# Splitting the VectorE mask preparation for the next batch into four steps spread over the probability loop of the switch body

A Trainium2 kernel in raw Bass, reviewed for correctness before it was run.

## The reference

~~~python
import numpy as np
import jax
import jax.numpy as jnp
def _softmax(x, axis=-1):
    return jax.nn.softmax(x, axis=axis)
def _gelu(x):
    return jax.nn.gelu(x, approximate=True)
def _silu(x):
    return jax.nn.silu(x)
def _sigmoid(x):
    return jax.nn.sigmoid(x)
def _layernorm(x, axis=-1, eps=1e-05):
    m = jnp.mean(x, axis=axis, keepdims=True)
    v = jnp.var(x, axis=axis, keepdims=True)
    return (x - m) / jnp.sqrt(v + eps)
def _scatter_add(tgt, idx, src, axis=0):
    return tgt.at[idx].add(src)
def _segment_sum(src, seg, n):
    return jax.ops.segment_sum(src, seg, n)
kernel_name = 'mk_xattn_seq_d1_seqx_r2_34e14f'
def setup_inputs(seed: int=0):
    np.random.seed(seed)
    _w = jnp.asarray
    def _rec_inputs():
        import jax
        import jax.numpy as jnp
        _rk = jax.random.key(seed)
        x = -0.0003929 + 0.9999 * jax.random.normal(jax.random.fold_in(_rk, 1), (8, 512, 1024), jnp.float32)
        _lenS = 512 - jax.random.randint(jax.random.fold_in(_rk, 7), (8,), 0, max(1, 512 // 4) + 1, jnp.int32)
        _lenS2 = 512 - jax.random.randint(jax.random.fold_in(_rk, 8), (8,), 0, max(1, 512 // 4) + 1, jnp.int32)
        _ctx_2048P = jax.random.normal(jax.random.fold_in(_rk, 11), (8, 16, 1024), jnp.float32)
        _ctx_2048c = jax.random.dirichlet(jax.random.fold_in(_rk, 511), 0.3 * jnp.ones((16,), jnp.float32), (8, 512))
        _ctx_2048t = jnp.einsum('bsk,bkd->bsd', _ctx_2048c, _ctx_2048P)
        _ctx_2048t = _ctx_2048t * jax.lax.rsqrt(jnp.mean(jnp.square(_ctx_2048t)) + 1e-12) * 0.953939
        ctx_2048 = -8.57375e-05 + 0.999917 * (_ctx_2048t + 0.3 * jax.random.normal(jax.random.fold_in(_rk, 611), (8, 512, 1024), jnp.float32))
        _validS = jnp.arange(512)[None, :] < _lenS[:, None]
        _validS2 = jnp.arange(512)[None, :] < _lenS2[:, None]
        _causal = jnp.tril(jnp.ones((512, 512), dtype=bool))
        mask_BxS2_bf1 = jnp.ones((8, 512), dtype=bool)
        return (x, ctx_2048, mask_BxS2_bf1)
    x, ctx_2048, mask_BxS2_bf1 = _rec_inputs()
    def _L0_xattn_setup():
        import jax, jax.numpy as jnp
        import numpy as np
        HIDDEN = 1024
        HEADS = 16
        HEAD_DIM = HIDDEN // HEADS
        LN_EPS = 1e-05
        GATE_INIT = 0.5
        def _layer_norm(x, gamma, beta):
            mu = jnp.mean(x, axis=-1, keepdims=True)
            var = jnp.mean(jnp.square(x - mu), axis=-1, keepdims=True)
            return (x - mu) * jax.lax.rsqrt(var + LN_EPS) * gamma + beta
        key = jax.random.key(seed)
        ks = jax.random.split(key, 8)
        B, T_TEXT, T_AUDIO = (4, 1024, 750)
        s = 0.02
        return {'hidden_states': jax.random.normal(ks[0], (B, T_TEXT, HIDDEN), jnp.float32), 'audio_kv': jax.random.normal(ks[1], (B, T_AUDIO, HIDDEN), jnp.float32), 'audio_attention_mask': jnp.ones((B, T_AUDIO), dtype=bool), 'Wq': jax.random.normal(ks[2], (HIDDEN, HIDDEN), jnp.float32) * s, 'Wk': jax.random.normal(ks[3], (HIDDEN, HIDDEN), jnp.float32) * s, 'Wv': jax.random.normal(ks[4], (HIDDEN, HIDDEN), jnp.float32) * s, 'Wo': jax.random.normal(ks[5], (HIDDEN, HIDDEN), jnp.float32) * s, 'ln_gamma': jnp.ones((HIDDEN,), jnp.float32), 'ln_beta': jnp.zeros((HIDDEN,), jnp.float32), 'gate': jnp.array([GATE_INIT], jnp.float32)}
    _L0_xattn_all = _L0_xattn_setup()
    _L0_xattn_in = {k: v for k, v in _L0_xattn_all.items() if k in ('Wq', 'Wk', 'Wv', 'Wo', 'ln_gamma', 'ln_beta', 'gate')}
    del _L0_xattn_all
    return {'x': x, 'ctx_2048': ctx_2048, 'mask_BxS2_bf1': mask_BxS2_bf1, 'L0_xattn_Wq': _L0_xattn_in['Wq'], 'L0_xattn_Wk': _L0_xattn_in['Wk'], 'L0_xattn_Wv': _L0_xattn_in['Wv'], 'L0_xattn_Wo': _L0_xattn_in['Wo'], 'L0_xattn_ln_gamma': _L0_xattn_in['ln_gamma'], 'L0_xattn_ln_beta': _L0_xattn_in['ln_beta'], 'L0_xattn_gate': _L0_xattn_in['gate']}
def reference(x, ctx_2048, mask_BxS2_bf1, L0_xattn_Wq, L0_xattn_Wk, L0_xattn_Wv, L0_xattn_Wo, L0_xattn_ln_gamma, L0_xattn_ln_beta, L0_xattn_gate):
    import jax
    import jax.numpy as jnp
    def _L0_xattn_ref(hidden_states, audio_kv, audio_attention_mask, Wq, Wk, Wv, Wo, ln_gamma, ln_beta, gate):
        import jax, jax.numpy as jnp
        import numpy as np
        HIDDEN = 1024
        HEADS = 16
        HEAD_DIM = HIDDEN // HEADS
        LN_EPS = 1e-05
        GATE_INIT = 0.5
        def _layer_norm(x, gamma, beta):
            mu = jnp.mean(x, axis=-1, keepdims=True)
            var = jnp.mean(jnp.square(x - mu), axis=-1, keepdims=True)
            return (x - mu) * jax.lax.rsqrt(var + LN_EPS) * gamma + beta
        B, Tt, D = hidden_states.shape
        Ta = audio_kv.shape[1]
        scale = HEAD_DIM ** (-0.5)
        a = _layer_norm(audio_kv, ln_gamma, ln_beta)
        Q = (hidden_states @ Wq.T).reshape(B, Tt, HEADS, HEAD_DIM).transpose(0, 2, 1, 3)
        K = (a @ Wk.T).reshape(B, Ta, HEADS, HEAD_DIM).transpose(0, 2, 1, 3)
        V = (a @ Wv.T).reshape(B, Ta, HEADS, HEAD_DIM).transpose(0, 2, 1, 3)
        scores = jnp.einsum('bhtd,bhsd->bhts', Q, K) * scale
        mask = audio_attention_mask[:, None, None, :]
        scores = jnp.where(mask, scores, jnp.float32(-jnp.inf))
        attn = jax.nn.softmax(scores, axis=-1)
        out = jnp.einsum('bhts,bhsd->bhtd', attn, V)
        out = out.transpose(0, 2, 1, 3).reshape(B, Tt, D)
        out = out @ Wo.T
        return hidden_states + jnp.tanh(gate) * out
    x = _L0_xattn_ref(x, ctx_2048, mask_BxS2_bf1, L0_xattn_Wq, L0_xattn_Wk, L0_xattn_Wv, L0_xattn_Wo, L0_xattn_ln_gamma, L0_xattn_ln_beta, L0_xattn_gate)
    return x
_drawn_inputs = setup_inputs
def setup_inputs(seed=0):
    import zlib
    import numpy as np
    out = dict(_drawn_inputs(seed))
    spreads = {'L0_xattn_ln_gamma': (1.0, 0.6), 'L0_xattn_ln_beta': (0.0, 0.428)}
    factors = {'L0_xattn_Wq': 4.139, 'L0_xattn_Wk': 4.16}
    for name, (base, spread) in spreads.items():
        noise = np.random.default_rng([zlib.crc32(name.encode()), seed]).standard_normal(out[name].shape)
        drawn = base * np.exp(spread * noise) if base else spread * noise
        out[name] = jnp.asarray(drawn.astype(out[name].dtype))
    for name, factor in factors.items():
        out[name] = (out[name] * factor).astype(out[name].dtype)
    return out
~~~

## The kernel before

This version passed the check below.

~~~python
from contextlib import ExitStack
import numpy as np
import concourse.bass as bass
from concourse import mybir
F32 = mybir.dt.float32
F32R = mybir.dt.float32r
U8 = mybir.dt.uint8
ACT = mybir.ActivationFunctionType
ALU = mybir.AluOpType
P = 128
B, T, D = 8, 512, 1024
HD = 64
KT = D // P
PAIRS = D // P
TB = T // P
UNITS = 2 * TB
BY_V = KT // 2
SCALE = HD ** -0.5
EPS = 1e-5
BIG = 3.0e38
MASKED = -1.0e30
WQ, WK, WV, WO = range(4)
LAST = B * PAIRS - 1
FILL_S = (0, 4, 4, 4, 4, 4, 5, 5)
FILL_T = (4, 2, 2, 2, 2, 2, 2, 2)
FILL_GAP = (4, 12)
FILL_O = (1, 1, 1, 1, 1, 1, 2, 0)
assert sum(FILL_S) + sum(FILL_T) + sum(FILL_GAP) + sum(FILL_O) == 3 * 3 * KT
def xattn_kernel(nc, xT, ctx, mask, wts, gamma, beta, gate, yT):
    es = ExitStack()
    with es:
        def sb(name, shape, dt=F32):
            return es.enter_context(nc.sbuf_tensor(name, shape, dt))
        def bank(name):
            return es.enter_context(nc.psum_tensor(name, [P, T], F32))
        def sem(name):
            return es.enter_context(nc.semaphore(name))
        xy = sb("xy", [P, 2, KT, T])
        cx = sb("cx", [P, TB, D])
        x_hi, x_lo = sb("x_hi", [P, KT, T], F32R), sb("x_lo", [P, KT, T], F32R)
        a_hi, a_lo = sb("a_hi", [P, KT, T], F32R), sb("a_lo", [P, KT, T], F32R)
        w_raw = sb("w_raw", [P, 2, D])
        w_hi, w_lo = sb("w_hi", [P, 4, D], F32R), sb("w_lo", [P, 4, D], F32R)
        q_st = sb("q_st", [P, 2, T], F32R)
        k_st = sb("k_st", [P, 2, 2, T], F32R)
        vt = sb("vt", [P, T])
        v_st = sb("v_st", [P, TB, 4, HD], F32R)
        prob = sb("prob", [P, UNITS, T])
        pt_hi, pt_lo = sb("pt_hi", [P, 2, T], F32R), sb("pt_lo", [P, 2, T], F32R)
        o_tmp, o32 = sb("o_tmp", [P, T]), sb("o32", [P, T])
        o_hi, o_lo = sb("o_hi", [P, T], F32R), sb("o_lo", [P, T], F32R)
        mask_u8 = sb("mask_u8", [P, T], U8)
        mask_add = sb("mask_add", [P, T])
        best, some, some_inv = sb("best", [P, 1]), sb("some", [P, 1]), sb("some_inv", [P, 1])
        tg_b = sb("tg_b", [P, 1])
        ident = sb("ident", [P, P])
        nmax, rsum, rinv = sb("nmax", [P, UNITS]), sb("rsum", [P, UNITS]), sb("rinv", [P, UNITS])
        bn = sb("bn", [P, TB, 2, 6])
        mv = sb("mv", [P, TB, 2])
        nmean, vpe, rstd, nhalf = (sb(n, [P, TB]) for n in ("nmean", "vpe", "rstd", "nhalf"))
        gam, bet = sb("gam", [P, KT]), sb("bet", [P, KT])
        gate_in, tg = sb("gate_in", [P, 1]), sb("tg", [P, 1])
        so = [bank("so0"), bank("so1")]
        pt = [bank("pt0"), bank("pt1")]
        pv = [bank("pv0"), bank("pv1")]
        po = so + pv
        pj = [bank("pj0"), bank("pj1")]
        const_ld, x_ld, ctx_ld, mask_ld = sem("const_ld"), sem("x_ld"), sem("ctx_ld"), sem("mask_ld")
        x_first, ctx_first = ([sem(f"{n}_first{i}") for i in range(4)] for n in ("x", "ctx"))
        w_ld = [sem("w_ld0"), sem("w_ld1")]
        y_st, kx_done = sem("y_st"), sem("kx_done")
        so_read = sem("so_read")
        pl_done = sem("pl_done")
        rinv_done, ql_done, kl_done, vl_done = sem("rinv_done"), sem("ql_done"), sem("kl_done"), sem("vl_done")
        oadd_done, ol_done = sem("oadd_done"), sem("ol_done")
        mask_done, factor_done = sem("mask_done"), sem("factor_done")
        bn_done, stat_done = sem("bn_done"), sem("stat_done")
        xlv_done, alv_done = sem("xlv_done"), sem("alv_done")
        tg_done, exp_done, vt_done, vh_done = sem("tg_done"), sem("exp_done"), sem("vt_done"), sem("vh_done")
        qh_done, kh_done, ph_done = sem("qh_done"), sem("kh_done"), sem("ph_done")
        otmp_done, oh_done, whi_done = sem("otmp_done"), sem("oh_done"), sem("whi_done")
        xh_done, at_done, ah_done = sem("xh_done"), sem("at_done"), sem("ah_done")
        ident_done, nhalf_done, scale_done, wlo_done = (
            sem("ident_done"), sem("nhalf_done"), sem("scale_done"), sem("wlo_done"))
        rstd_done, z_done, xlp_done, alp_done = sem("rstd_done"), sem("z_done"), sem("xlp_done"), sem("alp_done")
        s_done, vtr_done, t_done, pv_done, op_done = (
            sem("s_done"), sem("vtr_done"), sem("t_done"), sem("pv_done"), sem("op_done"))
        q_done, k_done, v_done, ct_done = sem("q_done"), sem("k_done"), sem("v_done"), sem("ct_done")
        def f32(ap):
            return ap.bitcast(F32)
        def at(i):
            return cx[:, :, i * P:(i + 1) * P]
        def blocks(ap):
            return ap.rearrange("p (s t) -> p s t", s=TB)
        lo_half, hi_half = slice(0, HD), slice(HD, P)
        def w_number(kind, k):
            return 4 * k + {WV: 5, WO: 6, WQ: 7, WK: 8}[kind]
        def w_slot(kind):
            return 1 if kind in (WV, WQ) else 0
        def w_loaded(kind, k):
            return 16 * (2 * k + {WV: 3, WQ: 4, WO: 4, WK: 5}[kind])
        block = es.enter_context(nc.Block())
        def run_loops(eng, body):
            with eng.Fori(0, B - 1) as b:
                with eng.Fori(0, PAIRS - 2) as j:
                    body(b * PAIRS + j, b, j, "plain")
                body(b * PAIRS + (PAIRS - 2), b, PAIRS - 2, "prepare")
                body(b * PAIRS + (PAIRS - 1), b, PAIRS - 1, "switch")
            with eng.Fori(0, PAIRS - 2) as j:
                body(j + (B - 1) * PAIRS, B - 1, j, "plain")
            body(LAST - 1, B - 1, PAIRS - 2, "plain")
            body(LAST, B - 1, PAIRS - 1, "last")
        @block.sync
        def _(sp):
            def load_w(kind, j, k):
                m, s = w_number(kind, k), w_slot(kind)
                sp.wait_ge(wlo_done, m - 1)
                sp.nop(nofuse=True)
                sp.dma_start(w_raw[:, s], wts[kind][bass.ds(j, 1)].rearrange("a p n -> p (a n)")).then_inc(w_ld[s], 16)
            def load_mask(b):
                sp.dma_start(mask_u8[:], mask[bass.ds(b, 1), :].to_broadcast((P, T))).then_inc(mask_ld, 16)
            sp.sem_inc(y_st, 16)
            sp.dma_start(w_raw[:, 0], wts[WQ][0]).then_inc(w_ld[0], 16)
            for s in range(TB):
                sp.dma_start(cx[:, s], ctx[0, s * P:(s + 1) * P]).then_inc(ctx_first[s], 16)
            sp.dma_start(gam[:], gamma).then_inc(const_ld, 16)
            sp.dma_start(bet[:], beta).then_inc(const_ld, 16)
            sp.dma_start(gate_in[:], gate.to_broadcast((P, 1))).then_inc(const_ld, 16)
            load_mask(0)
            for c in range(4):
                sp.dma_start(xy[:, 0, 2 * c:2 * c + 2].rearrange("p k t -> p (k t)"),
                             xT[0, :, c * 2 * T:(c + 1) * 2 * T]).then_inc(x_first[c], 16)
            sp.dma_start(w_raw[:, 1], wts[WK][0]).then_inc(w_ld[1], 16)
            for m, (kind, j) in enumerate([(WV, 0), (WQ, 1), (WK, 1)], 2):
                sp.wait_ge(wlo_done, m - 1)
                sp.dma_start(w_raw[:, m % 2], wts[kind][j]).then_inc(w_ld[m % 2], 16)
            def load_quarter(b, i):
                sp.wait_ge(y_st, b * 16 + 16)
                sp.wait_ge(alv_done, b * BY_V + BY_V)
                sp.wait_ge(alp_done, b * BY_V + BY_V)
                sp.nop(nofuse=True)
                sp.dma_start(xy[:, bass.ds((b + 1) % 2, 1), bass.ds(2 * i, 2)].rearrange("p a k t -> p (a k t)"),
                             xT[bass.ds(b + 1, 1), :, bass.ds(i * 2 * T, 2 * T)].rearrange("a p n -> p (a n)")
                             ).then_inc(x_ld, 16)
                sp.dma_start(cx[:, bass.ds(i, 1)].rearrange("p a d -> p (a d)"),
                             ctx[bass.ds(b + 1, 1), bass.ds(i * P, P)].rearrange("a p d -> p (a d)")
                             ).then_inc(ctx_ld, 16)
            def next_mask(b):
                sp.wait_ge(mask_done, b * 4 + 4)
                sp.nop(nofuse=True)
                load_mask(b + 1)
            def first_weights(j, k):
                load_w(WV, (j + 1) % PAIRS if isinstance(j, int) else j + 1, k)
                load_w(WO, j, k)
            def second_weights(j, k):
                load_w(WQ, (j + 2) % PAIRS if isinstance(j, int) else j + 2, k)
                load_w(WK, (j + 2) % PAIRS if isinstance(j, int) else j + 2, k)
                swap_k(k)
            def swap_k(k):
                sp.wait_ge(kl_done, k * 2 + 4)
                for h, (src, dst) in enumerate(((lo_half, hi_half), (hi_half, lo_half))):
                    for order in range(2):
                        sp.dma_start(f32(k_st[dst, h, order]), f32(k_st[src, h, 1 - order])).then_inc(kx_done, 16)
            def store_y(b):
                sp.wait_ge(so_read, (b + 1) * (16 * PAIRS) + 4)
                sp.nop(nofuse=True)
                sp.dma_start(yT[bass.ds(b, 1)].rearrange("a p n -> p (a n)"),
                             xy[:, bass.ds(b % 2, 1)].rearrange("p a k t -> p (a k t)")).then_inc(y_st, 16)
            def weights(j, k):
                first_weights(j, k)
                second_weights(j, k)
            def batch(b, first=False):
                k = b * PAIRS
                first_weights(0, k)
                if not first:
                    store_y(b - 1)
                second_weights(0, k)
                next_mask(b)
                with sp.Fori(1, 5) as j:
                    weights(j, j + k)
                    load_quarter(b, j - 1)
                for j in range(5, PAIRS):
                    weights(j, k + j)
            swap_k(-1)
            batch(0, first=True)
            with sp.Fori(1, B - 1) as b:
                batch(b)
            first_weights(0, LAST + 1 - PAIRS)
            store_y(B - 2)
            second_weights(0, LAST + 1 - PAIRS)
            with sp.Fori(1, PAIRS - 2) as j:
                weights(j, j + (B - 1) * PAIRS)
            weights(PAIRS - 2, LAST - 1)
            load_w(WO, PAIRS - 1, LAST)
            for n in range(KT):
                sp.wait_ge(so_read, B * (16 * PAIRS) + 4 - KT + n + 1)
                sp.dma_start(yT[B - 1, :, n * T:(n + 1) * T], xy[:, (B - 1) % 2, n]).then_inc(y_st, 16)
            sp.wait_ge(y_st, 16 * B + 16 * KT)
        @block.tensor
        def _(pe):
            def scores(k, u):
                h, t = divmod(u, TB)
                if u == 0:
                    pe.wait_ge(ql_done, k * 2 + 2)
                    pe.wait_ge(kx_done, k * 64 + 64)
                pe.wait_ge(so_read, k * 16 + (u + 1 if u < 2 else u + 3))
                for order in range(2):
                    mm = pe.matmul(so[u % 2][:], q_st[:, h, t * P:(t + 1) * P], k_st[:, h, order],
                                   start=order == 0, stop=order == 1)
                mm.then_inc(s_done, 1)
            def turn_v(k):
                pe.wait_ge(vt_done, k + 1)
                pe.wait_ge(ident_done, 2)
                for s in range(TB):
                    mm = pe.transpose(pj[0][:, s * P:(s + 1) * P], vt[:, s * P:(s + 1) * P], ident[:])
                mm.then_inc(vtr_done, 1)
            def turn_p(k, u, kind):
                h, s = divmod(u, TB)
                if s == 0:
                    pe.wait_ge(scale_done, k * UNITS + TB * (h + 1))
                pe.wait_ge(pl_done, k * UNITS + (u + 1))
                for t in range(TB):
                    mm = pe.transpose(pt[u % 2][:, t * P:(t + 1) * P], prob[:, h * TB + t, s * P:(s + 1) * P],
                                      ident[:])
                mm.then_inc(t_done, 1)
            def values(k, u):
                h, s = divmod(u, TB)
                if s == 0:
                    pe.wait_ge(vl_done, k + 1)
                pe.wait_ge(pl_done, k * UNITS + (u + 3))
                w = v_st[:, s, 2 * h:2 * h + 2].rearrange("p a d -> p (a d)")
                pe.matmul(pv[h][:], w, pt_hi[:, u % 2], start=s == 0, stop=False)
                pe.matmul(pv[h][:], w, pt_lo[:, u % 2], start=False, stop=s == TB - 1).then_inc(pv_done, 1)
            def partial_out(k, n, kind, stream):
                if n == 0:
                    pe.wait_ge(oh_done, k + 1)
                    pe.wait_ge(wlo_done, w_number(WO, k) + (0 if kind == "last" else 1))
                if n < 2:
                    pe.wait_ge(so_read, k * 16 + (UNITS + n + 3))
                if n >= 4:
                    pe.wait_ge(so_read, k * 16 + (UNITS + n + 1))
                cols = slice(n * P, (n + 1) * P)
                pe.matmul(po[n % 4][:], w_hi[:, WO, cols], o_hi[:], start=True, stop=False)
                pe.matmul(po[n % 4][:], w_lo[:, WO, cols], o_hi[:], start=False, stop=False)
                if n == 0:
                    take(stream, FILL_O[0])
                    pe.wait_ge(ol_done, k + 1)
                pe.matmul(po[n % 4][:], w_hi[:, WO, cols], o_lo[:], start=False, stop=True).then_inc(op_done, 1)
                if n:
                    take(stream, FILL_O[n])
            def projections(k, b, kind):
                first = isinstance(k, int) and k == -1
                for w, dst, done, s_hi, s_lo in ((WQ, pj[1], q_done, x_hi, x_lo), (WK, pj[0], k_done, a_hi, a_lo),
                                                 (WV, pj[1], v_done, a_hi, a_lo)):
                    if first:
                        pe.wait_ge(wlo_done, w + 1)
                        if w == WV:
                            pe.wait_ge(ql_done, 2)
                    elif w == WQ:
                        pe.wait_ge(wlo_done, k * 4 + 4)
                        pe.wait_ge(vt_done, k + 1)
                    elif w == WK:
                        pe.wait_ge(wlo_done, k * 4 + 5)
                        pe.wait_ge(vl_done, k + 1)
                    else:
                        pe.wait_ge(wlo_done, k * 4 + 6)
                        pe.wait_ge(ql_done, k * 2 + 4)
                    for i in range(KT):
                        if kind == "switch" and w != WV:
                            by_v, by_p = (xlv_done, xlp_done) if w == WQ else (alv_done, alp_done)
                            pe.wait_ge(by_v if i < BY_V else by_p, b * BY_V + (BY_V + i % BY_V + 1))
                        cols = slice(i * P, (i + 1) * P)
                        pe.matmul(dst[:], w_hi[:, w, cols], s_hi[:, i], start=i == 0, stop=False)
                        yield
                        pe.matmul(dst[:], w_hi[:, w, cols], s_lo[:, i], start=False, stop=False)
                        yield
                        mm = pe.matmul(dst[:], w_lo[:, w, cols], s_hi[:, i], start=False, stop=i == KT - 1)
                        if i == KT - 1:
                            mm.then_inc(done, 1)
                        yield
            def turn_ctx(k, b, i):
                if i == 0:
                    pe.wait_ge(z_done, b * TB + 2 * TB)
                if i < 2 and not (isinstance(k, int) and k == -1):
                    pe.wait_ge(pl_done, k * UNITS + (UNITS + 2))
                if i >= 2:
                    pe.wait_ge(at_done, b * KT + (KT + i - 1))
                for s in range(TB):
                    mm = pe.transpose(pt[i % 2][:, s * P:(s + 1) * P], cx[:, s, i * P:(i + 1) * P], ident[:])
                mm.then_inc(ct_done, 1)
            def take(stream, n):
                for _ in range(n):
                    next(stream, None)
            def body(k, b, j, kind):
                stream = iter(()) if kind == "last" else projections(k, b, kind)
                for u in range(UNITS):
                    scores(k, u)
                    if u == 0:
                        turn_v(k)
                    take(stream, FILL_S[u])
                if kind == "switch":
                    pe.wait_ge(at_done, b * KT + 2 * KT)
                for u in range(UNITS):
                    turn_p(k, u, kind)
                    take(stream, FILL_T[u])
                    if u:
                        values(k, u - 1)
                take(stream, FILL_GAP[0])
                values(k, UNITS - 1)
                take(stream, FILL_GAP[1])
                if kind == "prepare":
                    turn_ctx(k, b, 0)
                    turn_ctx(k, b, 1)
                for n in range(KT):
                    partial_out(k, n, kind, stream)
                    if kind == "prepare" and n + 2 < KT:
                        turn_ctx(k, b, n + 2)
            stream = projections(-1, -1, "switch")
            pe.wait_ge(ident_done, 2)
            for i in range(KT):
                turn_ctx(-1, -1, i)
                take(stream, 3)
            take(stream, 6 * KT)
            run_loops(pe, body)
        @block.scalar
        def _(act):
            def split_w(kind, k, number=None):
                s = w_slot(kind)
                act.wait_ge(w_ld[s], w_loaded(kind, k))
                if kind == WQ:
                    act.wait_ge(q_done, k + 2)
                if kind == WK:
                    act.wait_ge(k_done, k + 2)
                act.copy(w_hi[:, kind], w_raw[:, s]).then_inc(whi_done, 1)
            def split_wo(k, half):
                s, cols = w_slot(WO), slice(half * T, (half + 1) * T)
                if half == 0:
                    act.wait_ge(w_ld[s], w_loaded(WO, k))
                op = act.copy(w_hi[:, WO, cols], w_raw[:, s, cols])
                if half:
                    op.then_inc(whi_done, 1)
            def copy_vt(k):
                act.wait_ge(v_done, k + 1)
                act.copy(vt[:], pj[1][:]).then_inc(vt_done, 1)
            def exp(k, u):
                act.wait_ge(so_read, k * 16 + (u + 5))
                act.activation(prob[:, u], prob[:, u], ACT.Exp, bias=nmax[:, u:u + 1], scale=-1.0,
                               accum_out=rsum[:, u:u + 1]).then_inc(exp_done, 1)
            def v_high(k):
                act.wait_ge(vtr_done, k + 1)
                act.copy(v_st[:, :, 0:4:3], pj[0][:].rearrange("p (s h d) -> p s h d", s=TB, h=2)).then_inc(vh_done, 1)
            def q_high(k, h):
                if h == 0:
                    act.wait_ge(q_done, k + 2)
                half = hi_half if h else lo_half
                act.copy(q_st[half, h], pj[1][half]).then_inc(qh_done, 1)
            def k_high(k, h):
                if h == 0:
                    act.wait_ge(k_done, k + 2)
                half = hi_half if h else lo_half
                act.copy(k_st[half, h, 0], pj[0][half]).then_inc(kh_done, 1)
            def p_high(k, u):
                act.wait_ge(t_done, k * UNITS + (u + 1))
                act.copy(pt_hi[:, u % 2], pt[u % 2][:]).then_inc(ph_done, 1)
            def o_move(k, h):
                act.wait_ge(pv_done, k * UNITS + TB * (h + 1))
                src, dst = (lo_half, hi_half) if h else (hi_half, lo_half)
                act.copy(o_tmp[dst], pv[h][src]).then_inc(otmp_done, 1)
            def o_high(k):
                act.wait_ge(oadd_done, k * 2 + 2)
                act.copy(o_hi[:], o32[:]).then_inc(oh_done, 1)
            def x_high(k, b, i, parity):
                if isinstance(b, int) and b == -1:
                    act.wait_ge(x_first[i // 2], 16)
                elif i == 0:
                    act.wait_ge(x_ld, b * 64 + 64)
                    act.wait_ge(q_done, k + 2)
                    act.nop(nofuse=True)
                act.copy(x_hi[:, i], xy[:, bass.ds(parity, 1), i].rearrange("p a t -> p (a t)")).then_inc(xh_done, 1)
            def a_float(b, i):
                act.wait_ge(ct_done, b * KT + (KT + i + 1))
                act.activation(at(i), pt[i % 2][:].rearrange("p (s t) -> p s t", s=TB), ACT.Identity,
                               bias=bet[:, i:i + 1], scale=gam[:, i:i + 1]).then_inc(at_done, 1)
            def a_high(b, i):
                act.wait_ge(at_done, b * KT + (KT + i + 1))
                act.copy(blocks(a_hi[:, i]), at(i)).then_inc(ah_done, 1)
            def body(k, b, j, kind):
                last = kind == "last"
                copy_vt(k)
                v_high(k)
                for u in range(UNITS):
                    exp(k, u)
                    if kind == "switch":
                        if u < 6:
                            a_high(b, u)
                    elif u == 3 and not last:
                        split_w(WV, k)
                    if u == 6 and not last:
                        q_high(k, 0)
                for u in range(UNITS):
                    p_high(k, u)
                    if u == 1 and not last:
                        q_high(k, 1)
                    if kind == "switch" and u < 2:
                        a_high(b, 6 + u)
                    if kind == "switch" and u == 2:
                        split_w(WV, k)
                    if u in (3, 4):
                        split_wo(k, u - 3)
                    if u == UNITS - 1 and not last and kind != "prepare":
                        for h in range(2):
                            k_high(k, h)
                    if u == 5:
                        o_move(k, 0)
                    if kind == "prepare" and u:
                        x_high(k, b, u - 1, (b + 1) % 2)
                o_move(k, 1)
                o_high(k)
                if last:
                    return
                if kind == "prepare":
                    a_float(b, 0)
                    a_float(b, 1)
                    k_high(k, 0)
                    k_high(k, 1)
                    a_float(b, 2)
                    x_high(k, b, KT - 1, (b + 1) % 2)
                    a_float(b, 3)
                split_w(WQ, k)
                if kind == "prepare":
                    for i in range(4, KT):
                        a_float(b, i)
                split_w(WK, k)
            act.wait_ge(w_ld[0], 16)
            act.copy(w_hi[:, WQ], w_raw[:, 0]).then_inc(whi_done, 1)
            for i in range(KT):
                x_high(-1, -1, i, 0)
            act.wait_ge(const_ld, 48)
            act.activation(tg[:], gate_in[:], ACT.Tanh).then_inc(tg_done, 1)
            for i in range(KT):
                a_float(-1, i)
                if i == 1:
                    act.wait_ge(w_ld[1], 16)
                    act.copy(w_hi[:, WK], w_raw[:, 1]).then_inc(whi_done, 1)
            act.wait_ge(w_ld[0], 32)
            act.copy(w_hi[:, WV], w_raw[:, 0]).then_inc(whi_done, 1)
            q_high(-1, 0)
            q_high(-1, 1)
            act.wait_ge(w_ld[1], 32)
            act.copy(w_hi[:, WQ], w_raw[:, 1]).then_inc(whi_done, 1)
            for h in range(2):
                k_high(-1, h)
            act.wait_ge(w_ld[0], 48)
            act.copy(w_hi[:, WK], w_raw[:, 0]).then_inc(whi_done, 1)
            run_loops(act, body)
        @block.vector
        def _(dve):
            def row_max(k, u):
                dve.wait_ge(s_done, k * UNITS + (u + 1))
                dve.nop(nofuse=True)
                dve.wait_ge(mask_done, 4)
                dve.tensor_tensor_reduce(prob[:, u], so[u % 2][:], mask_add[:], -SCALE, BIG, ALU.add, ALU.min,
                                         nmax[:, u:u + 1]).then_inc(so_read, 1)
            def inverse_sums(k, i):
                dve.wait_ge(exp_done, k * UNITS + 2 * (i + 1))
                dve.reciprocal(rinv[:, 2 * i:2 * i + 2], rsum[:, 2 * i:2 * i + 2]).then_inc(rinv_done, 1)
            def v_low(k):
                dve.wait_ge(vh_done, k + 1)
                dve.tensor_tensor(v_st[:, :, 1:3], pj[0][:].rearrange("p (s h d) -> p s h d", s=TB, h=2),
                                  f32(v_st[:, :, 0:4:3]), ALU.subtract).then_inc(vl_done, 1)
            def q_low(k, h):
                dve.wait_ge(qh_done, k * 2 + (3 + h))
                src, dst = (hi_half, lo_half) if h else (lo_half, hi_half)
                dve.tensor_tensor(q_st[dst, h], pj[1][src], f32(q_st[src, h]), ALU.subtract).then_inc(ql_done, 1)
            def k_low(k, h):
                dve.wait_ge(kh_done, k * 2 + (3 + h))
                half = hi_half if h else lo_half
                dve.tensor_tensor(k_st[half, h, 1], pj[0][half], f32(k_st[half, h, 0]),
                                  ALU.subtract).then_inc(kl_done, 1)
            def p_low(k, u):
                dve.wait_ge(ph_done, k * UNITS + (u + 1))
                dve.tensor_tensor(pt_lo[:, u % 2], pt[u % 2][:], f32(pt_hi[:, u % 2]),
                                  ALU.subtract).then_inc(pl_done, 1)
            def o_add(k, h):
                dve.wait_ge(otmp_done, k * 2 + (h + 1))
                rows = hi_half if h else lo_half
                dve.tensor_tensor(o32[rows], pv[h][rows], o_tmp[rows], ALU.add).then_inc(oadd_done, 1)
            def o_low(k):
                dve.wait_ge(oh_done, k + 1)
                dve.tensor_tensor(o_lo[:], o32[:], f32(o_hi[:]), ALU.subtract).then_inc(ol_done, 1)
            def accumulate(k, n, parity):
                dve.wait_ge(op_done, k * KT + (n + 1))
                y = xy[:, bass.ds(parity, 1), n].rearrange("p a t -> p (a t)")
                dve.scalar_tensor_tensor(out=y, in0=po[n % 4][:], scalar=tg_b[:], in1=y,
                                         op0=ALU.mult, op1=ALU.add).then_inc(so_read, 1)
            def x_low(b, i, parity):
                dve.wait_ge(xh_done, b * KT + (KT + i + 1))
                dve.tensor_tensor(x_lo[:, i], xy[:, bass.ds(parity, 1), i].rearrange("p a t -> p (a t)"), f32(x_hi[:, i]),
                                  ALU.subtract).then_inc(xlv_done, 1)
            def a_low(b, i):
                dve.wait_ge(ah_done, b * KT + (KT + i + 1))
                dve.tensor_tensor(blocks(a_lo[:, i]), at(i), f32(blocks(a_hi[:, i])), ALU.subtract).then_inc(alv_done, 1)
            def build_mask(b):
                dve.wait_ge(mask_ld, b * 16 + 32)
                dve.tensor_scalar(mask_add[:], mask_u8[:], -1.0, -MASKED, ALU.add, ALU.mult).then_inc(mask_done, 1)
                dve.wait_ge(mask_done, b * 4 + 5)
                dve.tensor_reduce(out=best[:], in_=mask_add[:], op=ALU.max, axis=mybir.AxisListType.X
                                  ).then_inc(mask_done, 1)
                dve.wait_ge(mask_done, b * 4 + 6)
                dve.tensor_scalar(some[:], best[:], 0.0, None, ALU.is_ge).then_inc(mask_done, 1)
                dve.wait_ge(mask_done, b * 4 + 7)
                dve.reciprocal(some_inv[:], some[:]).then_inc(mask_done, 1)
                dve.wait_ge(mask_done, b * 4 + 8)
            def batch_factor(b):
                dve.wait_ge(so_read, b * (16 * PAIRS) + (16 * PAIRS + 4))
                dve.nop(nofuse=True)
                dve.scalar_tensor_tensor(out=tg_b[:], in0=some[:], scalar=some_inv[:], in1=tg[:],
                                         op0=ALU.mult, op1=ALU.mult).then_inc(factor_done, 1)
                dve.wait_ge(factor_done, b + 2)
            def row_stats(b, i):
                s, half = divmod(i, 2)
                if isinstance(b, int) and b == -1:
                    dve.wait_ge(ctx_first[s], 16)
                elif i == 0:
                    dve.wait_ge(ctx_ld, b * 64 + 64)
                dve.bn_stats(bn[:, s, half], cx[:, s, half * T:(half + 1) * T]).then_inc(bn_done, 1)
            def row_moments(b):
                dve.wait_ge(bn_done, b * 3 * TB + 5 * TB)
                dve.nop(nofuse=True)
                for s in range(TB):
                    dve.bn_aggr(mv[:, s], bn[:, s].rearrange("p a c -> p (a c)")).then_inc(bn_done, 1)
                dve.wait_ge(bn_done, b * 3 * TB + 6 * TB)
                dve.tensor_scalar(nmean[:], mv[:, :, 0], -1.0, None, ALU.mult).then_inc(stat_done, 1)
                dve.tensor_scalar(vpe[:], mv[:, :, 1], EPS, None, ALU.add).then_inc(stat_done, 1)
            def body(k, b, j, kind):
                last = kind == "last"
                parity = b % 2
                for u in range(UNITS):
                    row_max(k, u)
                    if u == 1:
                        v_low(k)
                    if u in (3, 5, 7):
                        inverse_sums(k, (u - 3) // 2)
                    if kind == "prepare" and u >= 2:
                        row_stats(b, u - 2)
                    if kind == "switch" and 2 <= u < 2 + BY_V:
                        a_low(b, u - 2)
                if not last:
                    q_low(k, 0)
                inverse_sums(k, 3)
                for u in range(UNITS):
                    p_low(k, u)
                    if u == 1 and not last:
                        q_low(k, 1)
                    if kind == "prepare" and u < 2:
                        row_stats(b, UNITS - 2 + u)
                    if kind == "prepare" and u == 2:
                        row_moments(b)
                    if u == 5:
                        o_add(k, 0)
                    if kind == "switch" and u == 4:
                        build_mask(b)
                if not last and kind != "prepare":
                    k_low(k, 0)
                    k_low(k, 1)
                o_add(k, 1)
                o_low(k)
                for n in range(KT):
                    accumulate(k, n, parity)
                    if kind == "prepare" and n < 2:
                        k_low(k, n)
                    if kind == "prepare" and 2 <= n < 2 + BY_V:
                        x_low(b, n - 2, (b + 1) % 2)
                if kind == "switch":
                    batch_factor(b)
            for i, s in enumerate((pl_done, pl_done, so_read, so_read, so_read, so_read)):
                dve.memset(nmax[:, i:i + 1], 0.0).then_inc(s, 1)
            for i in range(2 * TB):
                row_stats(-1, i)
            row_moments(-1)
            dve.wait_ge(rstd_done, 1)
            dve.nop(nofuse=True)
            for s in range(2):
                dve.tensor_scalar(cx[:, s], cx[:, s], nmean[:, s:s + 1], rstd[:, s:s + 1], ALU.add,
                                  ALU.mult).then_inc(z_done, 1)
            for i in range(BY_V):
                x_low(-1, i, 0)
            for i in range(KT):
                dve.wait_ge(at_done, i + 1)
                dve.tensor_copy(blocks(a_hi[:, i]), at(i)).then_inc(ah_done, 1)
                if i < BY_V:
                    a_low(-1, i)
            build_mask(-1)
            dve.wait_ge(tg_done, 1)
            batch_factor(-1)
            q_low(-1, 0)
            q_low(-1, 1)
            for h in range(2):
                k_low(-1, h)
            run_loops(dve, body)
        @block.gpsimd
        def _(pool):
            def scale_rows(k, u):
                if u % 2 == 0:
                    pool.wait_ge(rinv_done, k * 4 + (u // 2 + 1))
                    pool.nop(nofuse=True)
                pool.tensor_scalar(prob[:, u], prob[:, u], rinv[:, u:u + 1], 1.0, ALU.mult,
                                   ALU.mult).then_inc(scale_done, 1)
            def split_w(kind, k, less=0):
                pool.wait_ge(whi_done, w_number(kind, k) + (1 - less))
                pool.tensor_tensor(w_lo[:, kind], w_raw[:, w_slot(kind)], f32(w_hi[:, kind]),
                                   ALU.subtract).then_inc(wlo_done, 1)
            def norm_rows(b, blocks=range(TB)):
                pool.wait_ge(stat_done, b * 2 + 4)
                pool.tensor_tensor(rstd[:], vpe[:], nhalf[:], ALU.pow).then_inc(rstd_done, 1)
                pool.wait_ge(rstd_done, b + 2)
                pool.nop(nofuse=True)
                for s in blocks:
                    pool.tensor_scalar(cx[:, s], cx[:, s], nmean[:, s:s + 1], rstd[:, s:s + 1], ALU.add,
                                       ALU.mult).then_inc(z_done, 1)
            def x_low(b, i, parity):
                pool.wait_ge(xh_done, b * KT + (KT + i + 1))
                pool.nop(nofuse=True)
                pool.tensor_tensor(x_lo[:, i], xy[:, bass.ds(parity, 1), i].rearrange("p a t -> p (a t)"),
                                   f32(x_hi[:, i]), ALU.subtract).then_inc(xlp_done, 1)
            def a_low(b, i):
                pool.wait_ge(ah_done, b * KT + (KT + i + 1))
                pool.tensor_tensor(blocks(a_lo[:, i]), at(i), f32(blocks(a_hi[:, i])),
                                   ALU.subtract).then_inc(alp_done, 1)
            def body(k, b, j, kind):
                for u in range(UNITS):
                    scale_rows(k, u)
                    if kind == "switch" and u in (3, 5, 7):
                        a_low(b, BY_V + (u - 3) // 2)
                if kind == "last":
                    return split_w(WO, k, less=1)
                if kind == "switch":
                    a_low(b, KT - 1)
                split_w(WV, k)
                if kind == "prepare":
                    norm_rows(b)
                split_w(WO, k)
                if kind == "prepare":
                    for i in range(BY_V, KT):
                        x_low(b, i, (b + 1) % 2)
                split_w(WQ, k)
                split_w(WK, k)
            pool.memset(ident[:], 0.0).then_inc(ident_done, 1)
            pool.memset(nhalf[:], -0.5).then_inc(nhalf_done, 1)
            pool.wait_ge(ident_done, 1)
            pool.affine_select(out=ident[:], in_=ident[:], compare_op=ALU.not_equal, fill=1.0, base=0,
                               pattern=[[-1, P]], channel_multiplier=1).then_inc(ident_done, 1)
            pool.wait_ge(nhalf_done, 1)
            def split_first(m, kind):
                pool.wait_ge(whi_done, m + 1)
                pool.tensor_tensor(w_lo[:, kind], w_raw[:, m % 2], f32(w_hi[:, kind]),
                                   ALU.subtract).then_inc(wlo_done, 1)
            split_first(0, WQ)
            norm_rows(-1, range(2, TB))
            for i in range(BY_V, KT):
                x_low(-1, i, 0)
            split_first(1, WK)
            for i in range(BY_V, KT):
                a_low(-1, i)
            for m, kind in ((2, WV), (3, WQ), (4, WK)):
                split_first(m, kind)
            run_loops(pool, body)
def kernel(**inputs):
    import concourse.bacc as bacc
    from concourse.bass_utils import run_bass_kernel_spmd
    def arr(name):
        return np.asarray(inputs[name])
    def lay(a):
        return np.ascontiguousarray(a)
    def projection(w):
        return lay(w.reshape(PAIRS, P, KT, P).transpose(0, 3, 2, 1)).reshape(PAIRS, P, D)
    arrays = {
        "xT": lay(arr("x").reshape(B, T, KT, P).transpose(0, 3, 2, 1)).reshape(B, P, KT * T),
        "ctx": lay(arr("ctx_2048")),
        "mask": lay(arr("mask_BxS2_bf1")).view(np.uint8),
        "wq": projection(arr("L0_xattn_Wq")),
        "wk": projection(arr("L0_xattn_Wk")),
        "wv": projection(arr("L0_xattn_Wv")),
        "wo": lay(arr("L0_xattn_Wo").T).reshape(PAIRS, P, D),
        "gamma": lay(arr("L0_xattn_ln_gamma").reshape(KT, P).T),
        "beta": lay(arr("L0_xattn_ln_beta").reshape(KT, P).T),
        "gate": lay(arr("L0_xattn_gate").reshape(1, 1)),
    }
    nc = bacc.Bacc("TRN2", target_bir_lowering=False, num_devices=1)
    t = {n: nc.dram_tensor(f"in_{n}", a.shape, mybir.dt.from_np(a.dtype), kind="ExternalInput").ap()
         for n, a in arrays.items()}
    y = nc.dram_tensor("out_y", (B, P, KT * T), F32, kind="ExternalOutput").ap()
    xattn_kernel(nc, t["xT"], t["ctx"], t["mask"], [t["wq"], t["wk"], t["wv"], t["wo"]],
                 t["gamma"], t["beta"], t["gate"], y)
    r = run_bass_kernel_spmd(nc, [{f"in_{n}": a for n, a in arrays.items()}], core_ids=[0])
    out = np.asarray(r.results[0]["out_y"]).reshape(B, P, KT, T).transpose(0, 3, 2, 1)
    return np.ascontiguousarray(out).reshape(B, T, D)
~~~

## The change

The four dependent mask instructions formed a chain of self-waits run back to back in the last head pair of a batch, so VectorE idled for a full completion between each two. The change gives `build_mask` a step argument and places the steps after `p_low` iterations 2, 3, 4 and 6, so that other work covers each wait. The final wait on `mask_done` moves to `batch_factor`, the consumer of `some` and `some_inv`. The prologue calls the same four steps in a row.

~~~diff
--- before.py
+++ after.py
@@ -499,20 +499,24 @@
                                   ALU.subtract).then_inc(xlv_done, 1)
             def a_low(b, i):
                 dve.wait_ge(ah_done, b * KT + (KT + i + 1))
                 dve.tensor_tensor(blocks(a_lo[:, i]), at(i), f32(blocks(a_hi[:, i])), ALU.subtract).then_inc(alv_done, 1)
-            def build_mask(b):
-                dve.wait_ge(mask_ld, b * 16 + 32)
-                dve.tensor_scalar(mask_add[:], mask_u8[:], -1.0, -MASKED, ALU.add, ALU.mult).then_inc(mask_done, 1)
-                dve.wait_ge(mask_done, b * 4 + 5)
-                dve.tensor_reduce(out=best[:], in_=mask_add[:], op=ALU.max, axis=mybir.AxisListType.X
-                                  ).then_inc(mask_done, 1)
-                dve.wait_ge(mask_done, b * 4 + 6)
-                dve.tensor_scalar(some[:], best[:], 0.0, None, ALU.is_ge).then_inc(mask_done, 1)
-                dve.wait_ge(mask_done, b * 4 + 7)
-                dve.reciprocal(some_inv[:], some[:]).then_inc(mask_done, 1)
+            def build_mask(b, step):
+                if step == 0:
+                    dve.wait_ge(mask_ld, b * 16 + 32)
+                    dve.tensor_scalar(mask_add[:], mask_u8[:], -1.0, -MASKED, ALU.add, ALU.mult).then_inc(mask_done, 1)
+                if step == 1:
+                    dve.wait_ge(mask_done, b * 4 + 5)
+                    dve.tensor_reduce(out=best[:], in_=mask_add[:], op=ALU.max, axis=mybir.AxisListType.X
+                                      ).then_inc(mask_done, 1)
+                if step == 2:
+                    dve.wait_ge(mask_done, b * 4 + 6)
+                    dve.tensor_scalar(some[:], best[:], 0.0, None, ALU.is_ge).then_inc(mask_done, 1)
+                if step == 3:
+                    dve.wait_ge(mask_done, b * 4 + 7)
+                    dve.reciprocal(some_inv[:], some[:]).then_inc(mask_done, 1)
+            def batch_factor(b):
                 dve.wait_ge(mask_done, b * 4 + 8)
-            def batch_factor(b):
                 dve.wait_ge(so_read, b * (16 * PAIRS) + (16 * PAIRS + 4))
                 dve.nop(nofuse=True)
                 dve.scalar_tensor_tensor(out=tg_b[:], in0=some[:], scalar=some_inv[:], in1=tg[:],
                                          op0=ALU.mult, op1=ALU.mult).then_inc(factor_done, 1)
@@ -557,10 +561,10 @@
                     if kind == "prepare" and u == 2:
                         row_moments(b)
                     if u == 5:
                         o_add(k, 0)
-                    if kind == "switch" and u == 4:
-                        build_mask(b)
+                    if kind == "switch" and u in (2, 3, 4, 6):
+                        build_mask(b, (2, 3, 4, 6).index(u))
                 if not last and kind != "prepare":
                     k_low(k, 0)
                     k_low(k, 1)
                 o_add(k, 1)
@@ -589,9 +593,10 @@
                 dve.wait_ge(at_done, i + 1)
                 dve.tensor_copy(blocks(a_hi[:, i]), at(i)).then_inc(ah_done, 1)
                 if i < BY_V:
                     a_low(-1, i)
-            build_mask(-1)
+            for step in range(4):
+                build_mask(-1, step)
             dve.wait_ge(tg_done, 1)
             batch_factor(-1)
             q_low(-1, 0)
             q_low(-1, 1)
~~~

## The check

The check is the build for the chip, then a run in the instruction-level simulator with its race detector on. The run must end, and the outputs must be finite and agree with the reference within bounds. The ways it can end:

A. it passes
B. a data race: two accesses to the same memory (SBUF, PSUM or DRAM) that nothing orders, a PSUM bank conflict among them
C. a semaphore race: a wait that different increments can meet, or an increment or clear that is not ordered with a wait and can change what the wait sees
D. deadlock or hang: instructions wait on each other for ever, whether the build finds the cycle, the simulator stops, or the run times out
E. NaN or inf turns up in an output or on the way
F. wrong values: finite, but they differ from the reference by more than the check allows
G. a read of memory that was never written or still holds another tile's data, or an access out of bounds
H. the build refuses the kernel: no space, an operand or instruction that the hardware rules do not allow, or a check of the builder such as low-precision accumulation
I. the chip stops the program with an error

## The review, before the run

The change touches only the VectorE stream. At risk are the `mask_done` chain, the early overwrite of `mask_add`, and any ordering that the old trailing wait supplied to other instructions.

**`mask_add`, write after read.** Step 0 now runs after `p_low(k, 2)` instead of after `p_low(k, 4)`. The last reader of the old mask is `row_max(k, 7)`, which brings `so_read` to k\*16+12. `exp(k, 7)` waits for `k * 16 + (u + 5)` = k\*16+12. `inverse_sums(k, 3)` on VectorE waits for `exp_done` at k\*8+8, and it runs before the `p_low` loop starts. All eight reads are therefore complete before step 0, wherever it sits in that loop.

**`mask_add`, read after write.** Step 1 waits for `mask_done` at b\*4+5, the increment of step 0. `row_max` of the next batch follows that wait in program order. Its own `dve.wait_ge(mask_done, 4)` orders only the first batch, so step 1's wait is what matters, and it is kept.

**`best`, `some`, `some_inv`.** Step 2 waits for b\*4+6 before reading `best`, and step 3 waits for b\*4+7 before reading `some`. `batch_factor` reads `some` and `some_inv` after `dve.wait_ge(mask_done, b * 4 + 8)`, now its first line. The previous reader of `some` and `some_inv` is the preceding `batch_factor`, which ends with a wait on `factor_done`, so overwriting them is ordered.

**`mask_done` counts.** The prologue with b = -1 waits for 1, 2, 3 and 4. Batch 0 waits for 5, 6, 7 and 8. Batch 6 ends at 32. Each value is met by exactly one increment. The next batch's first increment comes after `batch_factor` has waited for b\*4+8, so no two increments can race for one wait.

**`mask_u8` and its DMA.** `next_mask(b)` waits for b\*4+4, meaning all four steps of the previous build. Step 0 waits for `mask_ld` at b\*16+32, which is 16 in the prologue and 128 for b = 6. The eight loads, `load_mask(0)` plus `next_mask(0..6)`, give 128. A load cannot overwrite bytes that step 0 still reads.

**Deadlock.** Moving step 0 two iterations earlier could matter only if the load depended on later work. `next_mask(b)` sits after the weights of pair 0, while step 0 runs in pair 7. Steps 1 to 3 wait only on earlier VectorE instructions. `p_low` may be delayed but depends on none of them circularly.

**Ordering lost with the trailing wait.** The wait for b\*4+8 used to sit before `p_low(k, 5)` and drained VectorE there. Plain bodies run the same `p_low`, `q_low`, `k_low` and `o_add` sequence with no `build_mask`, so none of those relied on it. The switch-only `a_low` is released through `alv_done`. `tg_b` is rewritten only after `so_read` reaches (b+1)\*128+4, all of the batch's accumulates.

**Placement.** `(2, 3, 4, 6).index(u)` gives steps 0, 1, 2, 3, each once. The condition is limited to "switch", and `u` is a Python integer. The prologue runs steps 0 to 3, then waits `tg_done`, `mask_done` ≥ 4 and `so_read` ≥ 4 (supplied by the four memsets on `so_read`).

**Build rules.** No operand, dtype or shape changed. Three waits before a `nop(nofuse=True)` already occur in `load_quarter`, so the longer wait list in `batch_factor` has a precedent.

**PSUM.** The mask steps touch SBUF only. The `pt` banks remain ordered by `t_done`, `ph_done` and `pl_done`.

**Numerics.** The same four instructions run on the same data.

The place that deserves the least trust is the relocated b\*4+8 wait, because `some_inv` rests on it. It stands before every use on both paths.

Chances: A 95%, B 2%, C 1%, D 1%, E 0.2%, F 0.3%, G 0.2%, H 0.2%, I 0.1%.

Forecast: A

## The result

The version passed the check.

## Why

The change moves four VectorE instructions and one wait. It stays correct because step 0 still follows the last read of the old mask, because every later step keeps its wait on the step before it, and because the final wait moves to the only reader of the final result.

**Overwriting `mask_add`.** Step 0 now follows `p_low(k, 2)`. The last reader of the old mask is `row_max(k, 7)`, whose increment brings `so_read` to k\*16+12. `exp(k, 7)` waits for that value through `act.wait_ge(so_read, k * 16 + (u + 5))`. `inverse_sums(k, 3)` then waits for `exp_done` at k\*8+8, and it stands before the `p_low` loop. All eight reads have ended wherever step 0 sits in that loop. Had step 0 gone into the scores loop before `row_max(k, 7)`, the later `row_max` trips of the old batch would have taken the new mask.

**The chain.** Steps 1, 2 and 3 wait for b\*4+5, b\*4+6 and b\*4+7. The tuple `(2, 3, 4, 6)` gives each step once and in order. A step missing from the tuple would leave `mask_done` one short, and the next wait for it would never be met.

**The relocated wait.** `dve.wait_ge(mask_done, b * 4 + 8)` is now the first line of `batch_factor`. In the prologue (b = -1) it asks for 4. There `so_read` reaches 4 from the opening memsets alone, and `tg_done` comes from ScalarE. This wait is therefore the only one that orders the reciprocal of `some` before the instruction that takes `some_inv` as a scalar. Dropping it during the split would have left that read unordered. The Trainium skill's "VectorE: DVE Perf Modes" reports such a same-engine scalar read coming back stale when no semaphore and no other VectorE operation stands between.

In the loop, the wait on `so_read` at b\*128+132 is met only by accumulates that stand after the reciprocal in the same queue. Whether the race detector would accept that wait alone is not run.

**Counts and the load.** The prologue ends at 4 and batch 6 ends at 32. `next_mask(b)` waits for b\*4+4, which is the whole of the previous build, so the new bytes cannot land on a `mask_u8` still being read. Eight loads give `mask_ld` 128, and step 0 for b = 6 asks for 6\*16+32 = 128. The load stands behind pair 0's weight loads in its queue, where no wait needs work later than pair 0, and it is awaited in pair 7, so the earlier position adds no cycle.

**What the old position also did.** It held VectorE before `p_low(k, 5)`. That guarded nothing else: `p_low`, `o_add` and `a_low` have their own waits and write other buffers.

**What the evidence does not settle.** The input mask is `jnp.ones((8, 512), dtype=bool)`. Each batch's `mask_add` is 0, and `some` and `some_inv` are 1. A stale mask, or a stale factor from the preceding batch, would give the same numbers. For the loop trips the value comparison says nothing about mask timing; the race detector and the waits above carry that part. Masked keys and fully masked rows are not run, and neither is any measurement of the time saved.

## On a chip

The simulator pass leaves open whether the chip gains any time from spreading the steps, and no chip run is shown. For order, the code keeps a semaphore wait between each dependent pair of mask instructions, which is one of the remedies the skill page on VectorE names for a same-engine read after write.

## The review in hindsight

The forecast was right. Two steps decided it. The first traced the last read of `mask_add` through `so_read`, `exp_done` and `inverse_sums(k, 3)`, which shows the earlier position of step 0 to be safe for any trip of the loop. The second followed the b\*4+8 wait to the head of `batch_factor` on both the loop path and the prologue path. The review also asked what else the old trailing wait had ordered and compared the plain bodies, which run the same neighbours without it.

One gap is real though harmless here. The review closes numerics with "The same four instructions run on the same data." It does not notice that the mask is all ones, so that a mistimed mask between batches could not appear as a wrong value. It also lists the prologue's `so_read` ≥ 4 as satisfied, without drawing the consequence that only the `mask_done` wait orders `some_inv` there.

## What to carry to other kernels

When a chain of dependent instructions is spread through a loop, recheck three things: that the last reader of the buffer overwritten first has finished at the new position, that each step still waits for the one before it, and that the final wait stands before the consumer on every path, the prologue included. Ask also what else the old wait was holding back. Look at the test data as well: where every batch has the same mask, a value comparison cannot show a stale one, and the ordering has to be proved from the waits.
